# A change to a kernel

A Trainium2 kernel in raw Bass. Each change is traced through the code before it is run; then its result is given, and at the end why.

## The inputs

From the reference program:

~~~python
kernel_name = 'mk_xattn_ffn_d1_seqx_r2_95a615'
~~~

The reference program's inputs, by name, type and shape:

~~~text
x: float32 [1, 4096, 512]
ctx_1024: float32 [1, 3202, 512]
L0_xattn_Wq: float32 [512, 512]
L0_xattn_bq: float32 [512]
L0_xattn_Wk: float32 [512, 512]
L0_xattn_bk: float32 [512]
L0_xattn_Wv: float32 [512, 512]
L0_xattn_bv: float32 [512]
L0_xattn_Wo: float32 [512, 512]
L0_xattn_bo: float32 [512]
L0_ffn_W_enc: float32 [512, 1024]
L0_ffn_b_enc: float32 [1024]
L0_ffn_W_s2c: float32 [1024, 64]
L0_ffn_b_s2c: float32 [64]
L0_ffn_Wr: float32 [64, 8]
L0_ffn_br: float32 [8]
L0_ffn_W1: float32 [8, 64, 512]
L0_ffn_b1: float32 [8, 512]
L0_ffn_W2: float32 [8, 512, 64]
L0_ffn_b2: float32 [8, 64]
L0_ffn_W_c2s: float32 [64, 1024]
L0_ffn_b_c2s: float32 [1024]
L0_ffn_W_dec: float32 [1024, 512]
L0_ffn_b_dec: float32 [512]
L0_ffn_ln_g: float32 [512]
L0_ffn_ln_b: float32 [512]
~~~

## The kernel

This version passes the check below. Parts that the changes do not touch are left out, as marked.

~~~python
from contextlib import ExitStack
import concourse.bass as bass
from concourse import mybir
F32 = mybir.dt.float32
F32R = mybir.dt.float32r
BF16 = mybir.dt.bfloat16
ALU = mybir.AluOpType
ACT = mybir.ActivationFunctionType
AX_X = mybir.AxisListType.X
P = 128
BLK = 512
NQ = 4096
NK = 3202
NK_PAD = 3584
D = 512
DC = D // P
H = 16
HD = 32
HG = P // HD
NG = H // HG
SCALE = HD ** -0.5
EPS = 1e-5
QB = NQ // BLK
KB = NK_PAD // BLK
KT = -(-NK // P)
K_LAST = NK - (KT - 1) * P
MASKED = -1e30
FH = 1024
FC = FH // P
M = 64
E = 8
EH = 512
EC = EH // P
def as_f32(ap):
    return ap.bitcast(F32)
def reach(eng, sem, n):
    if not isinstance(n, int) or n > 0:
        eng.wait_ge(sem, n)
# ... lines 39 to 45 left out
    def sb(self, name, shape, dt=F32):
        return self.ctx.enter_context(self.nc.sbuf_tensor(name, shape, dt))
# ... lines 48 to 51 left out
def project_keys_values(nc, ctxT, wkT, wvT, bk, bv, kT_hi, kT_lo, v_dram):
    ctx = ExitStack()
    with ctx:
# ... lines 55 to 86 left out
        with nc.Block() as block:
# ... lines 88 to 99 left out
            def _(pool):
                pool.dma_start(bk_col[:, :], bk).then_inc(bias_loaded, 16)
                pool.dma_start(bv_all[:, :], bv.partition_broadcast(P)).then_inc(bias_loaded, 16)
                def store(b, u, before, more):
                    cols = bass.ds(b * BLK, BLK)
                    pool.wait_ge(bank_free, 4 + JOBS * b + DC)
                    pool.dma_start(kT_hi[:, cols].rearrange("(c p) n -> p c n", p=P), as_f32(k_hi[:, u])).then_inc(k_stored[u], 16)
                    pool.dma_start(kT_lo[:, cols].rearrange("(c p) n -> p c n", p=P), as_f32(k_lo[:, u])).then_inc(k_stored[u], 16)
                    pool.wait_ge(bank_free, 4 + JOBS * b + 2 * DC)
                    pool.dma_start(v_dram[cols, :].rearrange("(t p) n -> p t n", p=P), v_out[:, u]).then_inc(v_stored[u], 16)
# ... lines 110 to 114 left out
            def _(act):
                for w, hi in enumerate((wk_hi, wv_hi)):
                    act.wait_ge(w_loaded[w], 16)
                    act.activation(hi[:, :, :], w_in[:, w], ACT.Copy).then_inc(w_hi_ready, 1)
                    if w == 0:
                        act.wait_ge(c_loaded[0], 16)
                        for c in range(DC):
                            act.activation(c_hi[:, 0, c], c_in[:, 0, c], ACT.Copy).then_inc(c_hi_ready, 1)
                def body(b, u, before, more):
# ... lines 124 to 129 left out
                    if more:
                        act.wait_ge(c_loaded[1 - u], 16 * (before + 1 + u))
                        for c in range(DC):
                            act.activation(c_hi[:, 1 - u, c], c_in[:, 1 - u, c], ACT.Copy).then_inc(c_hi_ready, 1)
                blocks(act, body)
            @block.vector
            def _(dve):
                dve.sem_inc(bank_free, 4)
                for w, (hi, lo) in enumerate(((wk_hi, wk_lo), (wv_hi, wv_lo))):
                    dve.wait_ge(w_hi_ready, w + 1)
                    dve.tensor_tensor(lo[:, :, :], w_in[:, w], as_f32(hi[:, :, :]), ALU.subtract).then_inc(w_lo_ready, 1)
                    if w == 0:
                        for c in range(DC):
                            dve.wait_ge(c_hi_ready, c + 1)
                            dve.tensor_tensor(c_lo[:, 0, c], c_in[:, 0, c], as_f32(c_hi[:, 0, c]), ALU.subtract).then_inc(c_lo_ready, 1)
# ... lines 145 to 161 left out
            def _(pe):
                pe.wait_ge(w_lo_ready, 1)
                def body(b, u, before, more):
                    pe.wait_ge(c_lo_ready, DC * (b + 1))
                    for n in range(JOBS):
# ... lines 167 to 170 left out
                        for c in range(DC):
# ... lines 172 to 179 left out
                            for k, (lhsT, rhs) in enumerate(terms):
                                mm = pe.matmul(bank[n % DC][:, :], lhsT, rhs, start=first, stop=(c == DC - 1 and k == 2))
                                first = False
                        mm.then_inc(job_done, 1)
                blocks(pe, body)
def project_queries(nc, x, wqT, bq, ident, neg_half, eps, qT_hi, qT_lo):
    ctx = ExitStack()
    with ctx:
# ... lines 188 to 223 left out
        with nc.Block() as block:
# ... lines 225 to 236 left out
            def _(pool):
# ... lines 238 to 243 left out
                def process(b, u, before, prepare_next):
# ... lines 245 to 248 left out
                    pool.dma_start(qT_hi[:, cols].rearrange("(c p) n -> p c n", p=P), as_f32(q_hi[:, u])).then_inc(q_stored[u], 16)
                    pool.dma_start(qT_lo[:, cols].rearrange("(c p) n -> p c n", p=P), as_f32(q_lo[:, u])).then_inc(q_stored[u], 16)
# ... lines 251 to 254 left out
            def _(act):
                act.wait_ge(w_loaded, 16)
                act.activation(wq_hi[:, :, :], w_in[:, :, :], ACT.Copy).then_inc(w_hi_ready, 1)
                def prepare(b, u, before):
                    for c in range(DC):
                        act.wait_ge(xT_done, DC * b + c + 1)
                        act.activation(xT_hi[:, u, c], tbank[c][:, :], ACT.Copy).then_inc(xT_hi_ready, 1)
# ... lines 262 to 272 left out
            def _(dve):
# ... lines 274 to 284 left out
                def low_parts(b, u):
                    for c in range(DC):
                        dve.wait_ge(xT_hi_ready, DC * b + c + 1)
                        dve.tensor_tensor(xT_lo[:, u, c], tbank[c][:, :], as_f32(xT_hi[:, u, c]), ALU.subtract).then_inc(xT_lo_ready, 1)
# ... lines 289 to 292 left out
                def first(b, u, before):
# ... lines 294 to 299 left out
                    dve.tensor_tensor(wq_lo[:, :, :], w_in[:, :, :], as_f32(wq_hi[:, :, :]), ALU.subtract).then_inc(w_lo_ready, 1)
# ... lines 301 to 315 left out
            def _(pe):
                def prepare(b, u, before):
                    pe.wait_ge(xn_ready, 4 * (b + 1))
                    reach(pe, xT_lo_ready, DC * b)
                    for c in range(DC):
                        for k in range(4):
                            mm = pe.transpose(tbank[c][:, k * P:(k + 1) * P], xn[:, u, k, c * P:(c + 1) * P], ident[:, :])
                        mm.then_inc(xT_done, 1)
                def process(b, u, before, prepare_next):
                    for n in range(DC):
# ... lines 326 to 331 left out
                        for c in range(DC):
                            cols = slice(n * P, (n + 1) * P)
                            for k, (w, xx) in enumerate(((wq_hi, xT_hi), (wq_hi, xT_lo), (wq_lo, xT_hi))):
                                mm = pe.matmul(bank[n][:, :], w[:, c, cols], xx[:, u, c],
                                               start=(c == 0 and k == 0), stop=(c == DC - 1 and k == 2))
                        mm.then_inc(job_done, 1)
# ... lines 338 to 346 stand in the diff
def key_tiles(j):
    return min(4 * j + 4, KT)
def key_chunks(j):
    return min(j + 1, KB)
STEPS = [(j, kt) for j in range(QB) for kt in range(key_tiles(j))]
ST = len(STEPS)
# ... lines 353 to 361 left out
def max_units(j):
    units = []
    for r in range(4):
        seen = min((4 * j + r + 1) * P, NK)
        for c in range(key_chunks(j)):
            n = min(BLK, seen - c * BLK)
            first_masked = (4 * j + r) * P - c * BLK
            masked = min(P, n - first_masked) if first_masked < n else 0
# ... lines 370 to 372 left out
UNITS = [max_units(j) for j in range(QB)]
# ... lines 374 to 382 left out
                jobs.append((j - 1, None))
            jobs.append((j, i))
    return jobs + [(QB - 1, None)]
MAX_JOBS = max_jobs()
SLOT = [sum(1 if i is None else 2 for _, i in MAX_JOBS[:q]) for q in range(len(MAX_JOBS) + 1)]
# ... lines 388 to 396 stand in the diff
        width = (BLK - max(0, kt - 4 * j) * P) / BLK
        at.append([])
        for piece in PIECES:
            at[-1].append(t)
            if isinstance(piece, int):
                t += W_SCORES * width
            elif piece == "values" or not pool_sums(j, kt):
                t += W_VALUES * width
    jobs = []
    for q in range(FIRST_LEAD if first else LEAD, len(MAX_JOBS)):
        j = MAX_JOBS[q][0]
        release = at[min(FIRST_STEP[j - QBUFS + 1] + 3, ST - 1)][0] if j >= QBUFS - 1 and MAX_JOBS[q][1] is not None else 0
        jobs.append((0, q, release, at[max(0, FIRST_STEP[j] - 3)][0]))
# ... lines 410 to 413 left out
    when, now = [], 0
# ... lines 415 to 419 left out
    for s in range(ST):
        steps.append([])
        for piece in range(len(PIECES)):
            steps[-1].append([])
            while n < len(jobs) and piece in JOBS_BEFORE and (
                    when[n] <= at[s][piece] or (s == ST - 1 and piece == JOBS_BEFORE[-1])):
                steps[-1][-1].append(jobs[n][:2])
# ... lines 427 to 433 stand in the diff
        k_sb = t.sb("k_sb", [P, HG, KT * P], F32R)
        v_sb = t.sb("v_sb", [P, KT, P])
        q_sb = [t.sb(f"q_sb{i}", [P, HG, BLK], F32R) for i in range(QBUFS)]
        pT = t.sb("pT", [P, SLOTS, HG, BLK])
        ones = t.sb("ones", [P, HD])
        part_sum = t.sb("part_sum", [P, 2, HG, BLK])
        row_max = t.sb("row_max", [P, 2, 4, HG, KB])
        neg_max = t.sb("neg_max", [P, 4, HG])
        neg_parts = t.sb("neg_parts", [P, 4, HG, 2], BF16)
        o_sb = t.sb("o_sb", [P, 2, BLK])
        den_cols, rden_col = t.sb("den_cols", [P, BLK]), t.sb("rden_col", [P, BLK // HD])
        rden, a_out = t.sb("rden", [P, BLK]), t.sb("a_out", [P, 2, BLK])
        s_bank, m_bank = t.banks(S_RING, "s_bank"), t.banks(M_RING, "m_bank")
# ... lines 447 to 449 left out
        const_ready, rows_ready = t.sem("att_const_ready"), t.sem("head_rows_ready")
        q_loaded = [t.sem(f"q_loaded{i}") for i in range(QBUFS)]
        k_loaded = [t.sem(f"k_loaded{c}") for c in range(KB)]
        v_loaded = [t.sem(f"v_loaded{c}") for c in range(KB)]
        unit_done, unit_max = t.sem("unit_done"), t.sem("unit_max")
        neg_ready = t.sem("neg_ready")
        maxT_done, max_rows = t.sem("maxT_done"), t.sem("max_rows")
        s_done = t.sem("s_done")
        exp_done = t.sem("exp_done")
# ... lines 459 to 463 left out
        TILES = HG * ST
        def groups(eng, body):
            body(0, True, False)
            with eng.Fori(1, NG - 1) as g:
                body(g, False, False)
            body(NG - 1, False, True)
        with nc.Block() as block:
            @block.sync
# ... lines 472 to 486 stand in the diff
                    n = min(BLK, KT * P - c * BLK)
                    sp.dma_start(v_sb[:, 4 * c:4 * c + n // P, :],
                                 v_dram[c * BLK:c * BLK + n, bass.ds(g * P, P)].rearrange("(t p) n -> p t n", p=P)
                                 ).then_inc(v_loaded[c], 16)
                def body(g, first, last):
                    if first:
                        for c in range(KB):
                            if c < QBUFS:
# ... lines 495 to 497 left out
                        load_weights(sp)
# ... lines 499 to 504 left out
                    if not last:
                        for c in range(KB):
                            if c < QBUFS - 1:
                                hold(sp, s_done, TILES * g + HG * FIRST_STEP[c + QBUFS + 1], passed)
                                load_q(g + 1, c)
                            through = FIRST_STEP[QB - 1] + min(4 * c + 4, KT)
                            hold(sp, s_done, TILES * g + HG * through, passed)
                            load_k(g + 1, c)
                            hold(sp, p_used, ST * g + through, passed)
                            load_v(g + 1, c)
                groups(sp, body)
# ... lines 516 to 526 stand in the diff
                            continue
                        if kt == 1:
                            reach(pool, block_done, (QB - 1) * g + max(0, j - 2))
                        reach(pool, exp_done, TILES * g + HG * (s + 1))
                        reach(pool, pool_added, PO * g + PO_BEFORE[s])
                        q0 = max(0, kt - 4 * j) * P
                        total = part_sum[:, j % 2, :, q0:]
                        pool.tensor_tensor(total, pT[:, (s - 1) % SLOTS, :, q0:] if kt == 1 else total,
                                           pT[:, s % SLOTS, :, q0:], ALU.add).then_inc(pool_added, 1)
                groups(pool, body)
            @block.scalar
            def _(act):
                def body(g, first, last):
                    def copy_block(j):
# ... lines 541 to 547 left out
                        act.activation(o_sb[:, j % 2], o_bank[:, :], ACT.Copy).then_inc(o_copied, 1)
                    def store_block(j):
                        reach(act, a_ready, QB * g + j + 1)
                        rows, cols = (g if j >= 0 else g - 1) * P, slice(j % QB * BLK, (j % QB + 1) * BLK)
                        act.dma_start(aT[bass.ds(rows, P), cols], a_out[:, j % 2]).then_inc(a_stored[j % 2], 16)
                    def max_to_rows(ahead, j):
                        reach(act, maxT_done, QB * (g + ahead) + j + 1)
# ... lines 555 to 561 stand in the diff
                            if MAX_JOBS[q][1] is None:
                                max_to_rows(ahead, MAX_JOBS[q][0])
                    steps = PLANS[first, last]
                    if first:
                        max_to_rows(0, 0)
                    for s, (j, kt) in enumerate(STEPS):
                        q0 = max(0, kt - 4 * j) * P
                        rows = P if kt < KT - 1 else K_LAST
                        reach(act, p_used, ST * g + s + 1 - SLOTS)
                        reach(act, pool_added, PO * g + (PO_BEFORE[s - SLOTS + 1 + (STEPS[s - SLOTS][1] == 0)] if s >= SLOTS else 0))
                        for jobs, h in zip(steps[s], PIECES):
# ... lines 573 to 581 stand in the diff
                            store_block(j - 1 if kt == 7 else -1)
                    if last:
                        copy_block(QB - 1)
                        store_block(QB - 1)
                groups(act, body)
                for i in range(2):
# ... lines 588 to 597 stand in the diff
                        j, i = MAX_JOBS[q]
                        if i is None:
                            return
                        r, h, c, n, _, _ = UNITS[j][i]
                        for odd in range(2):
                            reach(dve, unit_done, 2 * (NU * (g + ahead) + UNITS_BEFORE[j] + i) + odd + 1)
                            dve.tensor_reduce(row_max[:, j % 2, r, h + odd, c:c + 1], m_bank[(SLOT[q] + odd) % M_RING][:, 0:n],
# ... lines 605 to 627 left out
                    def invert(j):
                        reach(dve, den_taken, QB * g + j + 1)
                        reach(dve, rden_ready, QB * g + j)
                        dve.reciprocal(rden_col[:, :], den_cols[:, 0:BLK:HD]).then_inc(rden_col_ready, 1)
                    def spread(j):
                        reach(dve, rden_col_ready, QB * g + j + 1)
                        reach(dve, a_ready, QB * g + j)
                        dve.transpose(rden[:, :], rden_col[:, :].unsqueeze(2).to_broadcast([P, BLK // HD, HD])).then_inc(rden_ready, 1)
# ... lines 636 to 656 left out
                                normalise(j - 1)
                    if last:
                        take_denominators(QB - 1)
                        invert(QB - 1)
                        spread(QB - 1)
                        normalise(QB - 1)
# ... lines 663 to 669 stand in the diff
                        if slot < M_RING:
                            reach(pe, unit_max, 2 * NU * (g + ahead))
                            reach(pe, max_rows, 2 * QB * (g + ahead))
                            return
                        j, i, odd = SLOT_USER[slot - M_RING]
                        if i is None:
                            reach(pe, max_rows, 2 * (QB * (g + ahead) + j + 1))
                        else:
                            reach(pe, unit_max, 2 * (NU * (g + ahead) + UNITS_BEFORE[j] + i) + odd + 1)
# ... lines 679 to 682 left out
                        else:
                            pair(ahead, q, j, i)
                    def pair(ahead, q, j, i):
                        r, h, c, n, first_masked, masked = UNITS[j][i]
                        if i == 0:
# ... lines 688 to 703 stand in the diff
                        for r in range(4):
                            mm = pe.matmul(m_bank[SLOT[q] % M_RING][R_MAX[0]:R_MAX[0] + MAX_ROWS, r * P:(r + 1) * P],
                                           neg_parts[:, r].rearrange("p h k -> p (h k)"), ident_b[:, :], start=True, stop=True)
                        mm.then_inc(maxT_done, 1)
                    def scores(s, h):
                        j, kt = STEPS[s]
                        q0 = max(0, kt - 4 * j) * P
# ... lines 711 to 723 stand in the diff
                        rows = P if kt < KT - 1 else K_LAST
                        if kt < KT - 1:
                            reach(pe, exp_done, TILES * g + HG * (s + 1))
                        else:
                            hold(pe, exp_done, TILES * g + HG * (s + 1), passed_pe)
# ... lines 729 to 732 left out
                        for h in range(HG):
                            mm = pe.matmul(o_bank[h * HD:(h + 1) * HD, q0:], v_sb[0:rows, kt, h * HD:(h + 1) * HD],
                                           pT[0:rows, s % SLOTS, h, q0:], start=kt == 0, stop=kt == key_tiles(j) - 1)
                        if pool_sums(j, kt):
                            mm.then_inc(p_used, 1)
                    def denominators(s):
                        j, kt = STEPS[s]
                        last_tile = kt == key_tiles(j) - 1
                        if not pool_sums(j, kt):
                            q0 = max(0, kt - 4 * j) * P
                            rows = P if kt < KT - 1 else K_LAST
                            if kt == (2 if j else 0):
                                reach(pe, den_taken, QB * g + j)
                            for h in range(HG):
                                mm = pe.matmul(den_bank[h * HD:(h + 1) * HD, q0:], ones[0:rows, :], pT[0:rows, s % SLOTS, h, q0:],
                                               start=kt == (2 if j else 0), stop=j == 0 and last_tile)
                            mm.then_inc(p_used, 1)
                        if last_tile and j > 0:
                            reach(pe, pool_added, PO * g + PO_BEFORE[s + 1])
                            for h in range(HG):
                                mm = pe.matmul(den_bank[h * HD:(h + 1) * HD, :], ones[:, :], part_sum[:, j % 2, h], start=False, stop=True)
                            mm.then_inc(block_done, 1)
# ... lines 755 to 771 left out
def project_output(nc, x, aT, wo, wo_loaded, bo, ident, neg_half, eps, x1_dram, xT_hi, xT_lo, raw, later_weights):
    ctx = ExitStack()
    with ctx:
# ... lines 775 to 821 left out
        with nc.Block() as block:
            @block.sync
            def _(sp):
                def load_piece(n):
                    hold(sp, w_lo_ready, n + 1, passed)
                    stage, src, _, _ = later_weights[n]
                    sp.dma_start(stage, src).then_inc(piece_loaded, 16)
                sp.dma_start(bo_all[:, :], bo.partition_broadcast(P)).then_inc(bias_loaded, 16)
                def store(b, u, before):
                    rows = bass.ds(b * BLK, BLK)
                    hold(sp, x1_ready, 4 * (b + 1), passed)
                    sp.dma_start(x1_dram[rows, :].rearrange("(t p) n -> p t n", p=P), x1[:, :, :]).then_inc(x1_stored, 16)
                    if isinstance(b, int) and b in (2, QB - 1):
                        load_piece(1 if b == 2 else 2)
                def store_t(b, u, before):
                    cols = bass.ds(b * BLK, BLK)
                    hold(sp, t_lo_ready, DC * (b + 1), passed)
                    sp.dma_start(xT_hi[:, cols].rearrange("(c p) n -> p c n", p=P), as_f32(t_hi[:, :, :])).then_inc(t_stored, 16)
                    sp.dma_start(xT_lo[:, cols].rearrange("(c p) n -> p c n", p=P), as_f32(t_lo[:, :, :])).then_inc(t_stored, 16)
                    if isinstance(b, int) and b == QB - 2:
                        load_piece(3)
                def load(b, u, before):
                    hold(sp, a_lo_ready, DC * (b - 1), passed)
                    cols = bass.ds(b * BLK, BLK)
                    sp.dma_start(a_in[:, u], aT[:, cols].rearrange("(c p) n -> p c n", p=P)).then_inc(a_loaded[u], 16)
# ... lines 847 to 854 left out
            def _(act):
                act.wait_ge(wo_loaded, 16)
                act.activation(wo[:, 0:DC, :], raw[:, :, :], ACT.Copy).then_inc(w_hi_ready, 1)
                def split(b, u, before):
                    act.wait_ge(a_loaded[u], 16 * (before + 1))
                    reach(act, job_done, 4 * (b - 1))
                    for c in range(DC):
                        act.activation(a_hi[:, u, c], a_in[:, u, c], ACT.Copy).then_inc(a_hi_ready, 1)
                def copy_t(b, u, before):
                    reach(act, t_stored, 32 * b)
                    for c in range(DC):
                        act.wait_ge(t_done, DC * b + c + 1)
                        act.activation(t_hi[:, c], tbank[c][:, :], ACT.Copy).then_inc(t_hi_ready, 1)
                    if isinstance(b, int) and b in PIECE_AFTER:
# ... lines 869 to 871 left out
                        act.activation(hi, stage, ACT.Copy).then_inc(w_hi_ready, 1)
                blocks(act, split, nothing, copy_t)
            @block.gpsimd
            def _(pool):
                pool.wait_ge(bias_loaded, 16)
                def split(b, u, before):
                    for c in range(DC):
                        pool.wait_ge(a_hi_ready, DC * b + c + 1)
                        pool.tensor_tensor(a_lo[:, u, c], a_in[:, u, c], as_f32(a_hi[:, u, c]), ALU.subtract).then_inc(a_lo_ready, 1)
# ... lines 881 to 890 left out
            def _(dve):
                dve.wait_ge(w_hi_ready, 1)
                dve.tensor_tensor(wo[:, DC:2 * DC, :], raw[:, :, :], as_f32(wo[:, 0:DC, :]), ALU.subtract).then_inc(w_lo_ready, 1)
# ... lines 894 to 915 left out
                def behind(b, u, before):
                    for c in range(DC):
                        dve.wait_ge(t_hi_ready, DC * b + c + 1)
                        dve.tensor_tensor(t_lo[:, c], tbank[c][:, :], as_f32(t_hi[:, c]), ALU.subtract).then_inc(t_lo_ready, 1)
                    if not isinstance(b, int) or b < QB - 2:
                        normalise(b + 1, 1 - u)
                    if isinstance(b, int) and b in PIECE_AFTER:
# ... lines 923 to 925 left out
                        dve.tensor_tensor(lo, stage, as_f32(hi), ALU.subtract).then_inc(w_lo_ready, 1)
                blocks(dve, nothing, residual, behind)
            @block.tensor
            def _(pe):
                pe.wait_ge(w_lo_ready, 1)
                def project(b, u, before):
                    for n in range(4):
# ... lines 933 to 935 left out
                        rows = slice(n * P, (n + 1) * P)
                        for c in range(DC):
                            for k, (a, w) in enumerate(((a_hi, c), (a_hi, DC + c), (a_lo, c))):
                                mm = pe.matmul(bank[n][:, :], a[:, u, c, rows], wo[:, w], start=(c == 0 and k == 0),
                                               stop=(c == DC - 1 and k == 2))
                        mm.then_inc(job_done, 1)
                def transpose(b, u, before):
                    pe.wait_ge(xn_ready, 4 * (b + 1))
                    reach(pe, t_lo_ready, DC * b)
                    for c in range(DC):
                        for k in range(4):
                            mm = pe.transpose(tbank[c][:, k * P:(k + 1) * P], xn[:, u, k, c * P:(c + 1) * P], ident[:, :])
                        mm.then_inc(t_done, 1)
                blocks(pe, nothing, project, transpose)
PAIR = E // 2
GATE_AT = 2 * EC + 4
JOBS = FC + E * EC + PAIR + FC
RING = 4
AHEAD = 5
# ... lines 955 to 966 left out
def feed_forward(nc, xT_hi, xT_lo, x1_dram, w, we_hi, we_lo, wd_hi, wd_lo, w1_parts, hT, ident, neg_half, eps, out):
    ctx = ExitStack()
    with ctx:
# ... lines 970 to 987 left out
        same, first1, first2, gate = (t.sb(n, [P, 4, E]) for n in ("same", "first1", "first2", "gate"))
# ... lines 989 to 999 left out
        built, const_ready = t.sem("f_built"), t.sem("f_const_ready")
# ... lines 1001 to 1027 left out
        with nc.Block() as block:
# ... lines 1029 to 1077 left out
            def _(act):
# ... lines 1079 to 1088 left out
                def body(b, u, before, last):
                    def spikes_in(block, m, src):
                        reach(act, s_used, FC * (block - 1) + m + 1)
                        act.activation(sT[:, m], src[:, :], ACT.Sigmoid, bias=be_col[:, m:m + 1]).then_inc(ring_free, 1)
                    for n, (kind, k) in enumerate(RING_JOBS[last]):
# ... lines 1094 to 1103 left out
                        elif kind == "gate":
                            if k == 0:
                                reach(act, out_stored, 16 * b)
                            act.activation(g_sb[:, k], src[:, :], ACT.Copy).then_inc(ring_free, 1)
                        elif kind == "w1":
                            p, c, half = k // (2 * EC), k % (2 * EC) // 2, k % 2
                            act.wait_ge(h_used, E * EC // 2 * b + k // 2 + 1)
                            col = (2 * p + half) * EC + c
                            act.activation(hT[:, k % RING], src[:, :], ACT.Relu, bias=b1_col[:, col:col + 1]).then_inc(ring_free, 1)
                        else:
                            act.wait_ge(sp_lo_ready, FC * b + k + 1)
                            act.activation(sp_f[:, k % 2], src[:, :], ACT.Sigmoid, bias=bc_col[:, k:k + 1]).then_inc(ring_free, 1)
# ... lines 1116 to 1119 left out
                for n, stage in enumerate((y, hT)):
                    act.wait_ge(w1_loaded[n], 32)
                    act.activation(w1_parts[:, n * E // 2:(n + 1) * E // 2, :], stage[:, :, :], ACT.Copy).then_inc(w1_hi_ready, 1)
# ... lines 1123 to 1125 left out
            def _(dve):
                dve.memset(as_f32(g_parts[:, :]), 0.0)
                dve.sem_inc(sp_lo_ready, 2)
                dve.memset(base_e[:, :, :], 2.718281828459045).then_inc(const_ready, 1)
                dve.wait_ge(built, 3 + E)
                dve.tensor_copy(select[:, :, :], sel_f[:, :, :, :].rearrange("p a b c -> p a (b c)")).then_inc(const_ready, 1)
                for n, stage in enumerate((y, hT)):
                    low = w1_parts[M:P, n * E // 2:(n + 1) * E // 2, :]
                    dve.wait_ge(w1_hi_ready, n + 1)
                    dve.tensor_tensor(low, stage[M:P, :, :], as_f32(low), ALU.subtract).then_inc(w1_lo_ready, 1)
# ... lines 1136 to 1223 left out
            def _(pe):
# ... lines 1225 to 1227 left out
                def encode(dst, m, u):
                    cols = slice(m * P, (m + 1) * P)
                    for c in range(DC):
                        for k, (ww, xx) in enumerate(((we_hi, x_hi), (we_hi, x_lo), (we_lo, x_hi))):
                            mm = pe.matmul(dst[:, :], ww[:, c, cols], xx[:, u, c], start=(c == 0 and k == 0),
                                           stop=(c == DC - 1 and k == 2))
                    mm.then_inc(ring_done, 1)
                def body(b, u, before, last):
# ... lines 1236 to 1239 left out
                    def to_cont(m):
# ... lines 1241 to 1247 left out
                        mm = pe.matmul(acc[0][:, :], ws[:, m].rearrange("p a b -> p (a b)"), sT[:, m], start=m == 0, stop=m == FC - 1)
                        mm.then_inc(s_used, 1)
# ... lines 1250 to 1262 left out
                    def hidden(k):
                        p, c, half = k // (2 * EC), k % (2 * EC) // 2, k % 2
# ... lines 1265 to 1268 left out
                        for part in range(2):
                            mm = pe.matmul(dst[:, :], w1_parts[:, 2 * p + half, c * P:(c + 1) * P], c_parts[:, part],
                                           start=part == 0, stop=part == 1)
                        mm.then_inc(ring_done, 1)
                    def expert_out(q):
# ... lines 1274 to 1277 left out
                        for half in range(2):
                            mm = pe.matmul(acc[2 + p % 2][half * M:(half + 1) * M, :], w2[:, (2 * p + half) * EC + c, :],
                                           hT[:, (2 * q + half) % RING], start=c == 0, stop=c == EC - 1)
                        mm.then_inc(h_used, 1)
                    def router():
                        pe.wait_ge(c_f_ready, b + 1)
                        for k in range(4):
                            mm = pe.matmul(acc[1][:, k * E:(k + 1) * E], c_f[:, k * P:(k + 1) * P], wr[:, :], start=True, stop=True)
                        mm.then_inc(logits_done, 1)
                    def spread_gates():
                        encode_next(1)
                        pe.wait_ge(gate_ready, b + 1)
                        for k in range(4):
                            mm = pe.transpose(acc[1][0:E, k * P:(k + 1) * P], gate[:, k], ident[:, :])
                        mm.then_inc(gT_done, 1)
# ... lines 1293 to 1312 left out
                    def decode(m):
                        pe.wait_ge(sp_lo_ready, 2 + FC * b + m + 1)
                        for k in range(4):
                            rows = slice(k * P, (k + 1) * P)
                            for n, (a, ww) in enumerate(((sp_hi, wd_hi), (sp_hi, wd_lo), (sp_lo, wd_hi))):
                                mm = pe.matmul(acc[k][:, :], a[:, m % 2, rows], ww[:, m], start=(m == 0 and n == 0),
                                               stop=(m == FC - 1 and n == 2))
                        mm.then_inc(sp_used, 1)
# ... lines 1321 to 1333 left out
                pe.wait_ge(const_ready, 2)
                blocks(pe, body)
def decoder_layer(nc, a):
    ctx = ExitStack()
    with ctx:
        t = Tools(nc, ctx)
        def scratch(name, shape, dt):
            return nc.dram_tensor(name, shape, dt, kind="Internal").ap()
        kT_hi, kT_lo = scratch("kT_hi", (D, NK_PAD), F32), scratch("kT_lo", (D, NK_PAD), F32)
        v_dram = scratch("v_dram", (NK_PAD, D), F32)
        qT_hi, qT_lo = scratch("qT_hi", (D, NQ), F32), scratch("qT_lo", (D, NQ), F32)
        aT = scratch("aT", (D, NQ), F32)
# ... lines 1346 to 1376 stand in the diff
        project_keys_values(nc, a["ctxT"], a["wkT"], a["wvT"], a["bk"], a["bv"], kT_hi, kT_lo, v_dram)
        project_queries(nc, a["x"], a["wqT"], a["bq"], ident, neg_half, eps, qT_hi, qT_lo)
        raw = t.sb("raw", [P, DC, D])
# ... lines 1380 to 1386 stand in the diff
        assert E == 2 * DC and EH == D == BLK and RING == DC and FH == 2 * D
        pieces = []
        for i in range(2):
            half = slice(i * DC // 2, (i + 1) * DC // 2)
            pieces.append((raw[:, :, :].rearrange("p (c h) n -> p c (h n)", h=2),
                           a["W_enc"][i * D // 2:(i + 1) * D // 2, :].rearrange("(c p) n -> p c n", p=P),
                           we_hi[:, half, :], we_lo[:, half, :]))
        for i in range(2):
            half = slice(i * FC // 2, (i + 1) * FC // 2)
            pieces.append((raw[:, :, :], a["W_dec"][i * FH // 2:(i + 1) * FH // 2, :].rearrange("(c p) n -> p c n", p=P),
                           wd_hi[:, half, :], wd_lo[:, half, :]))
        project_output(nc, a["x"], aT, wo_w1, wo_loaded, a["bo"], ident, neg_half, eps, x1, nT_hi, nT_lo, raw, pieces)
# ... lines 1399 to 1422 left out
~~~

## The check

Each version is built for the chip and then run in the instruction-level simulator with its race detector on. The run must end, and the outputs must be finite and agree with the reference within bounds. A version can fail by a data race, a semaphore race, a deadlock, NaN or inf, wrong values, a read of memory that it has not written, or a refusal by the build. The simulator fills memory that was never written with NaN and refuses most reads of bytes that still belong to an earlier tile.

## Change 1, to the kernel above

~~~diff
--- before.py
+++ after.py
@@ -338,9 +338,9 @@
                 blocks(pe, prepare, process)
 HALF = P // 2
 BASE = (0, HALF)
+TILE = (slice(0, HALF), slice(HALF, P))
 MAX_ROWS = 2 * HG
-R_MAX = (HALF + HD, HD)
-ROWS = (R_MAX[0] + MAX_ROWS, P)
+R_MAX = (HD, HALF + HD)
 SLOTS = 5
 QBUFS = 4
 S_RING, M_RING = 3, 3
@@ -388,9 +388,9 @@
 SLOT_USER = [(j, i, odd) for j, i in MAX_JOBS for odd in range(1 if i is None else 2)]
 FIRST_LEAD = MAX_JOBS.index((0, None)) + 1
 LEAD = MAX_JOBS.index((LEAD_BLOCKS - 1, None))
-W_SCORES, W_VALUES = 1, 0.8
-PIECES = (0, 1, "values", "denominators", 2, 3)
-JOBS_BEFORE = (2, 5)
+W_SCORES, W_VALUES = 1, 2.4
+PIECES = (0, "values", 2, "denominators")
+JOBS_BEFORE = (1, 3)
 def plan(first, last):
     t, at = 0, []
     for j, kt in STEPS:
@@ -427,7 +427,7 @@
                 n += 1
     return steps
 PLANS = {(first, last): plan(first, last) for first, last in ((True, False), (False, False), (False, True))}
-def attend(nc, qT_hi, qT_lo, kT_hi, kT_lo, v_dram, aT, ident_b, mask, maskT, head_rows, load_weights):
+def attend(nc, qT_hi, qT_lo, kT_hi, kT_lo, v_dram, aT, ident_b, ident2, mask2, maskT2, head_rows, load_weights):
     ctx = ExitStack()
     with ctx:
         t = Tools(nc, ctx)
@@ -472,15 +472,17 @@
             def _(sp):
                 def load_q(g, j):
                     for odd in range(2):
-                        for row, src in ((BASE[odd], qT_hi), (BASE[odd] + HD, qT_lo), (BASE[1 - odd], qT_hi)):
-                            sp.dma_start(as_f32(q_sb[j % QBUFS][row:row + HD, odd::2, :]),
+                        for row, at, src in ((0, 0, qT_hi), (HD, 0, qT_lo), (0, 1, qT_hi)):
+                            row += BASE[odd]
+                            sp.dma_start(as_f32(q_sb[j % QBUFS][row:row + HD, at::2, :]),
                                          src[bass.ds(g * P, P), j * BLK:(j + 1) * BLK].rearrange(
                                              "(a b d) n -> b d a n", b=2, d=HD)[odd]).then_inc(q_loaded[j % QBUFS], 16)
                 def load_k(g, c):
                     n = min(BLK, KT * P - c * BLK)
                     for odd in range(2):
-                        for row, src in ((BASE[odd], kT_hi), (BASE[odd] + HD, kT_hi), (BASE[1 - odd], kT_lo)):
-                            sp.dma_start(as_f32(k_sb[row:row + HD, odd::2, c * BLK:c * BLK + n]),
+                        for row, at, src in ((0, 0, kT_hi), (HD, 0, kT_hi), (0, 1, kT_lo)):
+                            row += BASE[odd]
+                            sp.dma_start(as_f32(k_sb[row:row + HD, at::2, c * BLK:c * BLK + n]),
                                          src[bass.ds(g * P, P), c * BLK:c * BLK + n].rearrange(
                                              "(a b d) n -> b d a n", b=2, d=HD)[odd]).then_inc(k_loaded[c], 16)
                 def load_v(g, c):
@@ -516,11 +518,6 @@
             @block.gpsimd
             def _(pool):
                 pool.memset(ones[:, :], 1.0).then_inc(const_ready, 1)
-                pool.wait_ge(const_ready, 1)
-                pool.memset(as_f32(k_sb[HD:HALF, 1::2, :]), 0.0).then_inc(const_ready, 1)
-                for buf in q_sb:
-                    pool.memset(as_f32(buf[HD:HALF, 1::2, :]), 0.0).then_inc(const_ready, 1)
-                pool.wait_ge(const_ready, 2 + QBUFS)
                 def body(g, first, last):
                     for s, (j, kt) in enumerate(STEPS):
                         if not pool_adds(j, kt):
@@ -555,7 +552,7 @@
                         bank = m_bank[SLOT[MAX_JOBS.index((j, None))] % M_RING]
                         src = bank[R_MAX[0]:R_MAX[0] + MAX_ROWS, :].unsqueeze(1).to_broadcast([MAX_ROWS, HG // 2, BLK])
                         for odd in range(2):
-                            act.activation(q_sb[j % QBUFS][R_MAX[odd]:R_MAX[odd] + MAX_ROWS, odd::2, :], src, ACT.Copy
+                            act.activation(q_sb[j % QBUFS][R_MAX[odd]:R_MAX[odd] + MAX_ROWS, 1::2, :], src, ACT.Copy
                                            ).then_inc(max_rows, 1)
                     def transposed_maxima(jobs):
                         for ahead, q in jobs:
@@ -573,9 +570,10 @@
                             transposed_maxima(jobs)
                             if not isinstance(h, int):
                                 continue
-                            reach(act, s_done, TILES * g + HG * s + h + 1)
-                            act.activation(pT[0:rows, s % SLOTS, h, q0:], s_bank[(HG * s + h) % S_RING][0:rows, q0:],
-                                           ACT.Exp, scale=SCALE).then_inc(exp_done, 1)
+                            for n in range(HG * s + h, HG * s + h + 2):
+                                reach(act, s_done, TILES * g + n + 1)
+                                act.activation(pT[0:rows, s % SLOTS, n % HG, q0:], s_bank[n % S_RING][0:rows, q0:],
+                                               ACT.Exp, scale=SCALE).then_inc(exp_done, 1)
                         if kt == 0 and (j > 0 or not first):
                             copy_block(j - 1)
                         if kt == 7 or (j == 1 and kt == 2 and not first):
@@ -588,10 +586,9 @@
                     act.wait_ge(a_stored[i], 16 * NG * QB // 2)
             @block.vector
             def _(dve):
-                dve.wait_ge(const_ready, 2)
                 for h in range(HG):
                     rows = slice(R_MAX[h % 2], R_MAX[h % 2] + MAX_ROWS)
-                    dve.tensor_copy(k_sb[rows, h, :], head_rows[h % 2][rows, h:h + 1].to_broadcast([MAX_ROWS, KT * P])
+                    dve.tensor_copy(k_sb[rows, h | 1, :], head_rows[h % 2][rows, h:h + 1].to_broadcast([MAX_ROWS, KT * P])
                                     ).then_inc(rows_ready, 1)
                 def body(g, first, last):
                     def take_max(ahead, q):
@@ -663,7 +660,7 @@
                 groups(dve, body)
             @block.tensor
             def _(pe):
-                pe.wait_ge(const_ready, 2 + QBUFS)
+                pe.wait_ge(const_ready, 1)
                 pe.wait_ge(rows_ready, HG)
                 def body(g, first, last):
                     def slot_free(ahead, slot):
@@ -688,16 +685,20 @@
                             reach(pe, q_loaded[j % QBUFS], 16 * LOADS * (QB // QBUFS * (g + ahead) + j // QBUFS + 1))
                         if c == j and r == 0 and h == 0:
                             reach(pe, k_loaded[c], 16 * LOADS * (g + ahead + 1))
+                        out = [m_bank[(SLOT[q] + odd) % M_RING] for odd in range(2)]
                         for odd in range(2):
                             slot_free(ahead, SLOT[q] + odd)
-                            rows = slice(BASE[odd], BASE[odd] + HALF)
-                            mm = pe.matmul(m_bank[(SLOT[q] + odd) % M_RING][:, 0:n], q_sb[j % QBUFS][rows, h + odd, r * P:(r + 1) * P],
-                                           k_sb[rows, h + odd, c * BLK:c * BLK + n], start=True, stop=not masked)
+                            rows = TILE[odd]
+                            mm = pe.matmul(out[odd][:, 0:n], q_sb[j % QBUFS][rows, h, r * P:(r + 1) * P],
+                                           k_sb[rows, h, c * BLK:c * BLK + n], start=True, stop=not masked)
                             if not masked:
                                 mm.then_inc(unit_done, 1)
-                        for odd in range(2) if masked else ():
-                            pe.matmul(m_bank[(SLOT[q] + odd) % M_RING][:, first_masked:n], ident_b[:, :], mask[:, 0:masked],
-                                      start=False, stop=True).then_inc(unit_done, 1)
+                        for half in range(2) if masked else ():
+                            for odd in range(2):
+                                mm = pe.matmul(out[odd][:, first_masked:n], ident2[TILE[odd], half, :],
+                                               mask2[TILE[odd], half, 0:masked], start=False, stop=half == 1)
+                                if half == 1:
+                                    mm.then_inc(unit_done, 1)
                     def transpose_max(ahead, q, j):
                         reach(pe, neg_ready, 3 * (QB * (g + ahead) + j + 1))
                         slot_free(ahead, SLOT[q])
@@ -711,13 +712,24 @@
                         if h == 0 and kt == 0:
                             reach(pe, max_rows, 2 * (QB * g + j + 1))
                         n = HG * s + h
-                        reach(pe, exp_done, TILES * g + max(0, n - S_RING + 1))
-                        out = s_bank[n % S_RING]
-                        mm = pe.matmul(out[:, q0:], k_sb[0:ROWS[h % 2], h, kt * P:(kt + 1) * P],
-                                       q_sb[j % QBUFS][0:ROWS[h % 2], h, q0:], start=True, stop=kt < 4 * j)
-                        if kt >= 4 * j:
-                            mm = pe.matmul(out[:, q0:q0 + P], ident_b[:, :], maskT[:, :], start=False, stop=True)
-                        mm.then_inc(s_done, 1)
+                        out = [s_bank[(n + odd) % S_RING] for odd in range(2)]
+                        keys, q = slice(kt * P, (kt + 1) * P), q_sb[j % QBUFS]
+                        for odd in range(2):
+                            reach(pe, exp_done, TILES * g + max(0, n + odd - S_RING + 1))
+                            rows = TILE[odd]
+                            pe.matmul(out[odd][:, q0:], k_sb[rows, h, keys], q[rows, h, q0:], start=True, stop=False)
+                        for odd in range(2):
+                            rows = slice(BASE[odd], R_MAX[odd] + MAX_ROWS)
+                            mm = pe.matmul(out[odd][:, q0:], k_sb[rows, h + 1, keys], q[rows, h + 1, q0:],
+                                           start=False, stop=kt < 4 * j)
+                            if kt < 4 * j:
+                                mm.then_inc(s_done, 1)
+                        for half in range(2) if kt >= 4 * j else ():
+                            for odd in range(2):
+                                mm = pe.matmul(out[odd][:, q0:q0 + P], ident2[TILE[odd], half, :], maskT2[TILE[odd], half, :],
+                                               start=False, stop=half == 1)
+                                if half == 1:
+                                    mm.then_inc(s_done, 1)
                     def weigh_values(s):
                         j, kt = STEPS[s]
                         q0 = max(0, kt - 4 * j) * P
@@ -1346,31 +1358,37 @@
         x1 = scratch("x1_dram", (NQ, D), F32)
         nT_hi, nT_lo = scratch("nT_hi", (D, NQ), F32), scratch("nT_lo", (D, NQ), F32)
         ident, ident_b = t.sb("ident", [P, P]), t.sb("ident_b", [P, P], BF16)
-        mask, maskT = t.sb("mask", [P, P], BF16), t.sb("maskT", [P, P], BF16)
+        ident2 = t.sb("ident2", [P, 2, P], BF16)
+        mask2, maskT2 = t.sb("mask2", [P, 2, P], BF16), t.sb("maskT2", [P, 2, P], BF16)
         head_rows = [t.sb(f"head_rows{odd}", [P, HG]) for odd in range(2)]
         neg_half, eps = t.sb("neg_half", [P, 4]), t.sb("eps", [P, 4])
         built = t.sem("const_built")
         with nc.Block() as block:
             @block.gpsimd
             def _(pool):
-                for m in (ident, ident_b, mask, maskT):
+                for m in (ident, ident_b):
                     pool.memset(m[:, :], 0.0).then_inc(built, 1)
+                for m in (ident2, mask2, maskT2):
+                    pool.memset(m[:, :, :], 0.0).then_inc(built, 1)
                 for rows in head_rows:
                     pool.memset(rows[:, :], 1.0).then_inc(built, 1)
                 pool.memset(neg_half[:, :], -0.5).then_inc(built, 1)
                 pool.memset(eps[:, :], EPS).then_inc(built, 1)
-                pool.wait_ge(built, 8)
+                pool.wait_ge(built, 9)
                 for m in (ident, ident_b):
                     pool.affine_select(out=m[:, :], in_=m[:, :], compare_op=ALU.not_equal, fill=1.0, base=0,
                                        pattern=[[-1, P]], channel_multiplier=1).then_inc(built, 1)
-                pool.affine_select(out=mask[:, :], in_=mask[:, :], compare_op=ALU.is_ge, fill=MASKED, base=0,
-                                   pattern=[[-1, P]], channel_multiplier=1).then_inc(built, 1)
-                pool.affine_select(out=maskT[:, :], in_=maskT[:, :], compare_op=ALU.is_ge, fill=MASKED, base=0,
-                                   pattern=[[1, P]], channel_multiplier=-1).then_inc(built, 1)
+                for rows in TILE:
+                    pool.affine_select(out=ident2[rows], in_=ident2[rows], compare_op=ALU.not_equal, fill=1.0, base=0,
+                                       pattern=[[HALF, 2], [-1, P]], channel_multiplier=1).then_inc(built, 1)
+                    pool.affine_select(out=mask2[rows], in_=mask2[rows], compare_op=ALU.is_ge, fill=MASKED, base=0,
+                                       pattern=[[HALF, 2], [-1, P]], channel_multiplier=1).then_inc(built, 1)
+                    pool.affine_select(out=maskT2[rows], in_=maskT2[rows], compare_op=ALU.is_ge, fill=MASKED, base=0,
+                                       pattern=[[-HALF, 2], [1, P]], channel_multiplier=-1).then_inc(built, 1)
                 for rows, base in zip(head_rows, R_MAX):
                     pool.affine_select(out=rows[:, :], in_=rows[:, :], compare_op=ALU.is_ge, fill=0.0, base=-base,
                                        pattern=[[-2, HG]], channel_multiplier=1).then_inc(built, 1)
-                pool.wait_ge(built, 14)
+                pool.wait_ge(built, 19)
                 for rows, base in zip(head_rows, R_MAX):
                     pool.affine_select(out=rows[:, :], in_=rows[:, :], compare_op=ALU.is_ge, fill=0.0, base=base + 1,
                                        pattern=[[2, HG]], channel_multiplier=-1).then_inc(built, 1)
@@ -1380,7 +1398,7 @@
         wo_loaded = t.sem("wo_loaded")
         def load_weights(sp):
             sp.dma_start(raw[:, :, :], a["woT"].rearrange("(c p) n -> p c n", p=P)).then_inc(wo_loaded, 16)
-        attend(nc, qT_hi, qT_lo, kT_hi, kT_lo, v_dram, aT, ident_b, mask, maskT, head_rows, load_weights)
+        attend(nc, qT_hi, qT_lo, kT_hi, kT_lo, v_dram, aT, ident_b, ident2, mask2, maskT2, head_rows, load_weights)
         we_hi, we_lo = t.sb("we_hi", [P, DC, FH], F32R), t.sb("we_lo", [P, DC, FH], F32R)
         wd_hi, wd_lo = t.sb("wd_hi", [P, FC, D], F32R), t.sb("wd_lo", [P, FC, D], F32R)
         wo_w1 = t.sb("wo_w1", [P, E, EH], F32R)
~~~

### Trace

1. Hunks in order.
- Constants: `TILE` = rows 0:64, 64:128; `R_MAX` becomes (32, 96); `ROWS` goes.
- Plan: `PIECES = (0, "values", 2, "denominators")`, `JOBS_BEFORE = (1, 3)`, new weights.
- `attend` takes `ident2, mask2, maskT2`.
- `load_q`, `load_k`: new rows and slots in `q_sb`, `k_sb`; six DMAs each, as before.
- Pool: the memsets of `k_sb`, `q_sb` rows 32:64 go, with two `const_ready` waits.
- `max_to_rows`: output to slots `1::2`.
- Act: two Exp per integer piece, on `s_done`, `exp_done`, `s_bank[n % 3]`.
- DVE: `const_ready` wait goes; head rows go to slot `h | 1`.
- PE: `const_ready` wait becomes 1.
- `pair`: slot `h`, rows `TILE[odd]`, masks by halves into `m_bank`.
- `scores`: two heads per call, in `s_bank[(n + odd) % 3]`.
- Constants block: new tiles, `built` waits 9 and 19.

2. New layout. For odd = 0, slots 0 and 2 get q hi in rows 0:32 and q lo in 32:64, and slots 1 and 3 get q hi in rows 0:32; odd = 1 repeats this at rows 64:128 and 64:96. For k the same places hold hi, hi, lo. `[odd]` selects head 2a + odd, which lands in slot 2a + `at`. The first score matmul (slot h, 64 rows) gives k_hi·q_hi + k_hi·q_lo; the second (slot h + 1, rows 0:40 or 64:104) gives k_lo·q_hi plus the maximum rows. All three terms appear once.

3. Is any row read unwritten now that the memsets are gone? `slice(BASE[odd], R_MAX[odd] + MAX_ROWS)` ends at 40 or 104. Rows 32:40 and 96:104 of slots 1, 3 come from the DVE copy (k) and `max_to_rows` (q). Rows 40:64 and 104:128 of those slots are outside every slice. `pair` reads slot h, with `h + odd` indexing `row_max`, so h is 0 or 2, and those slots are DMA-filled on all 128 rows. Every read row has a writer.

4. Removed waits. `const_ready` now gets one printed increment, from `ones`; PE waits for 1. DVE's copies read `head_rows` from the earlier block and write rows no DMA or memset touches: h = 0 to rows 32:40 slot 1, h = 1 to 96:104 slot 1, h = 2 to 32:40 slot 3, h = 3 to 96:104 slot 3. The four targets are disjoint and `rows_ready` reaches 4.

5. Maximum rows. `head_rows[odd]` keeps 1.0 where 0 ≤ p − base − 2h ≤ 1, with `base` from `zip(head_rows, R_MAX)`; for h = 3, base 96, that is partitions 102 and 103, the rows 6, 7 that `"p h k -> p (h k)"` gives head 3. `transpose_max` now writes PSUM partitions 32:40, a start at a multiple of 32, and Act reads the same `R_MAX[0]` slice. Act's outputs start at 32 and 96. Indices agree.

6. `built` count. Memsets: 2 + 3 + 2 + 2 = 9. Selects: 2 + 2 × 3 + 2 = 10, total 19. Both waits equal the full count issued. A final wait, if any, lies in the lines left out.

7. Masks. With the channel counted from the slice start (k = 0..63), `ident2` is 1 where k + 64·half − m = 0, and `mask2` is filled where k + 64·half < n. Summing both halves gives out[m, n] = MASKED for n > m, as the old `mask` did. `maskT2` fills where n < k + 64·half: query before key. If the channel were the absolute partition, rows 64:128 would be shifted by 64 in both tiles and odd heads would lose the mask on queries or keys 0..63. The Trainium skill does not say which count applies, so this is an open risk of wrong values.

8. `s_bank` ring, g = 0. Step 0, h = 0: n = 0, 1 use banks 0, 1 with no wait. h = 2: n = 2 uses bank 2; n = 3 uses bank 0 after `exp_done ≥ 1`. Step 1, h = 0: n = 4 uses bank 1 after `exp_done ≥ 2`, n = 5 bank 2 after ≥ 3. Exp of tile m needs `s_done ≥ m + 1`, raised by earlier calls only, so the chain has no cycle. In any trip tile n waits for Exp of n − 3, the last reader of its bank. For the first call of a later group the wait is `TILES * g`, all earlier Exps. `s_done` rises twice per call, each on the last matmul into its bank, 4 per step, matching `TILES = HG * ST`. The Trainium skill, TensorE: Matmul & The Clock Gate, states that matmuls start and end in program order, so the increments are in tile order.

9. Row tiles and banks. The Trainium skill, PSUM — Partial Sum Buffer, warns that different row tiles may not write one bank at the same time. Does that occur? Within a call, rows 0:64 write only `out[0]` and rows 64:128 only `out[1]`, different banks; both mask halves for one bank use the same `TILE[odd]`. Across calls bank 0 passes from the low tile (n = 0) to the high tile (n = 3), but n = 3 waits on Exp 0, which waited on `s_done ≥ 1`. In `pair`, `slot_free` waits on `unit_max` or `max_rows` of the previous user, which waited on `unit_done` or `maxT_done`. The semaphore chain separates the tiles.

10. Accumulation flags. One `start=True` per bank covers `q0:`, later matmuls add inside it. The 40-row operands start at partition 0 or 64 for both inputs, float32r on both sides; mask operands are bf16 on 64 rows. Output width is at most 512. `stop=half == 1` closes each masked group once and `unit_done` still rises twice per pair, even then odd.

11. Plan order. Act walks `zip(steps[s], PIECES)` and handles jobs before pieces 1 and 3; PE follows the same plan in lines 755 to 771, which are left out. For a `max_to_rows` job before piece 1, Act has issued Exp 4s, 4s + 1, which of PE's work in step s need only piece 0; PE issues `transpose_max` after that piece. The write into `q_sb` rows 32:40, 96:104 follows `maxT_done`, raised after all scores of the buffer's earlier block in PE order, and scores of block j wait `max_rows ≥ 2(QB·g + j + 1)`. The new weights shift job positions within the same release and deadline expressions; the placing code in lines 410 to 419 is partly left out.

12. Space: three 512-byte tiles replace two of 256 bytes, about 1 KiB more per partition. No PSUM bank is added.

13. Weighing. No printed line gives a certain fault. The possible ones are wrong values from the channel count on sliced `affine_select` (step 7) and a deadlock from the shifted plan (step 11), neither shown by the code. The riskiest new access is the high row tile writing a bank last written by the low tile, closed by `reach(pe, exp_done, TILES * g + max(0, n + odd - S_RING + 1))`. The version is expected to pass.

Verdict before the run: it passes the check (chance of passing: 66 in 100).

### Result

The version failed with a data race.

~~~text
RaceCondition: Serialization hazard (Pool instruction with Q7 core 4 reading SBUF partitions 64-79 then Pool instruction with Q7 core 0 reading SBUF partitions 64-79): the earlier instruction is Pool instruction #16 and engine Pool is only synchronized with Pool instructions through #13 when the current instruction issues; two Q7 cores both reading, or both writing, the same 16 SBUF partitions at the same time can corrupt data and hang the Pool engine (seen on trn2 hardware). Make the Pool engine wait for the earlier instruction's completion before it issues the current one.
Earlier instruction:
I-65 :  PL TensorScalarAffineSelect out=[dt.bfloat16@ident_b_set:[[128, 128], [1, 128]]] in=[R[Pool_val_1065353216_66], dt.bfloat16@ident_b_set:[[128, 128], [1, 128]]] base=0 pattern=[[-1, 128]] channel_multiplier=1 compare_op=AluOpType.not_equal fill_value=nan  update:S[const_built]++1
Current instruction:
I-77 :  PL TensorScalarAffineSelect out=[dt.bfloat16@ident2_set+16384:[[256, 64], [1, 256]]] in=[R[Pool_val_1065353216_78], dt.bfloat16@ident2_set+16384:[[256, 64], [1, 256]]] base=0 pattern=[[64, 2], [-1, 128]] channel_multiplier=1 compare_op=AluOpType.not_equal fill_value=nan  update:S[const_built]++1
~~~

## Trying a fix

Pool counts its Q7 cores from the operand's start partition. The earlier line is the `ident_b` select, #16, on 128 partitions: its core 4 has partitions 64-79. The current line is `ident2` at +16384, which is 64 rows of 256, so its core 0 has 64-79. `for rows in TILE:` brought in the sliced selects; the last wait before them, `pool.wait_ge(built, 9)`, covers memsets only. The three high selects therefore need every full-tile select finished: 9 + 2 = 11. The low selects use cores 0 to 3 on partitions 0-63, so they need no separation from the high ones. The same slip follows the loop: `head_rows` selects span 128 partitions again, with core 4 on 64-79, so they need 11 + 6 = 17. The existing 19 comes too late for them.

~~~diff
--- before.py
+++ after.py
@@ -1379,4 +1379,5 @@
                     pool.affine_select(out=m[:, :], in_=m[:, :], compare_op=ALU.not_equal, fill=1.0, base=0,
                                        pattern=[[-1, P]], channel_multiplier=1).then_inc(built, 1)
+                pool.wait_ge(built, 11)
                 for rows in TILE:
                     pool.affine_select(out=ident2[rows], in_=ident2[rows], compare_op=ALU.not_equal, fill=1.0, base=0,
@@ -1386,4 +1387,5 @@
                     pool.affine_select(out=maskT2[rows], in_=maskT2[rows], compare_op=ALU.is_ge, fill=MASKED, base=0,
                                        pattern=[[-HALF, 2], [1, P]], channel_multiplier=-1).then_inc(built, 1)
+                pool.wait_ge(built, 17)
                 for rows, base in zip(head_rows, R_MAX):
                     pool.affine_select(out=rows[:, :], in_=rows[:, :], compare_op=ALU.is_ge, fill=0.0, base=-base,
~~~

Both changes of core mapping now stand behind a full wait: 11 before the sliced selects, 17 before the `head_rows` selects. Each count equals the increments issued so far, so neither wait can stall, and later increments are issued after it. No space is added. The first fault stopped the run early, so a wrong mask from the channel count, or a fault in the attention plan, could still show. The printed waits there agree, which makes passing likely. Chance of passing: 82 in 100.

The patched version passed the check.

The run confirms that the two waits clear the race and that no second fault shows in the simulator; the patched version was not run on a chip. The patch cures the fault and keeps the whole change. `pool.wait_ge(built, 11)` also holds the low selects, which need no wait; a wait for 14 between the trips would spare them that. The run did not test either wait alone.

## Why change 1 failed

The deciding rule comes from the message: two Q7 cores may not both read, or both write, the same 16 partitions at once, even in different tensors. The Trainium skill, GPSIMD Engine Reference, agrees that consecutive Pool instructions are no barrier between cores. Before the change every select of this block started at partition 0, so each partition kept one core. The message reports corruption and hangs seen on trn2; this kernel on a chip is not run.

The trace in hindsight. Step 6 counted correctly and closed on "Both waits equal the full count issued". It never asked what orders the ten selects between those waits. Its remark that a final wait might lie in the lines left out is also wrong: the hunk runs to line 1376, the printed `project_keys_values` call follows it directly, and no final `pool.wait_ge` stands there. Step 7 examined the sliced `affine_select` for values only.

The diff held a sign. The removed memsets on `k_sb[HD:HALF, 1::2, :]` and `buf[HD:HALF, 1::2, :]`, which start at partition 32, stood between `pool.wait_ge(const_ready, 1)` and `pool.wait_ge(const_ready, 2 + QBUFS)`: Pool waiting on itself around tensors unrelated to `ones`. Step 4 treated these waits as bookkeeping. The new `TILE[1]` selects had no such wait between them and the full-height selects on either side.

Step 13, "No printed line gives a certain fault", is false. So is its choice of the riskiest new access: the high row tile writing a bank last written by the low tile stands unchanged in the patched version, which passed. Its two named risks, the channel count and the shifted plan, stand unchanged there too, so neither fails in the simulator; on a chip they are not run.

To carry over. When a change adds a Pool instruction whose operand starts at a different partition from that of another Pool instruction, adjacent or not, see whether two different cores then read, or write, the same 16 partitions. If so, check that Pool waits for the earlier one's completion before it issues the later one, even where the tensors differ. Operands that share no such partitions, as the low and high selects here, need no wait for this. A removed wait of Pool on its own semaphore is worth explaining before it is dismissed.
